# A change to a kernel

A Trainium2 kernel in raw Bass. Each change is traced through the code before it is run; then its result is given, and at the end why.

## The inputs

From the reference program:

~~~python
kernel_name = 'mk_flamingo_gated_d1_seqx_r4_15d10f'
~~~

The reference program's inputs, by name, type and shape:

~~~text
x: float32 [8, 100, 1024]
ctx_4096: float32 [8, 361, 1024]
g_xattn: float32 [1]
g_ffn: float32 [1]
L0_xattn_Wq: float32 [1024, 4096]
L0_xattn_Wk: float32 [1024, 1024]
L0_xattn_Wv: float32 [1024, 1024]
L0_xattn_Wo: float32 [4096, 1024]
L0_xattn_q_norm_w: float32 [128]
L0_xattn_k_norm_w: float32 [128]
L0_ffn_router_w: float32 [8, 1024]
L0_ffn_router_b: float32 [8]
L0_ffn_A: float32 [8, 16, 1024]
L0_ffn_Bm: float32 [8, 1024, 16]
~~~

## The kernel

This version passes the check below. Parts that the changes do not touch are left out, as marked.

~~~python
from contextlib import ExitStack
import numpy as np
import concourse.bass as bass
from concourse import mybir
F32 = mybir.dt.float32
F32R = mybir.dt.float32r
U32 = mybir.dt.uint32
ACT = mybir.ActivationFunctionType
ALU = mybir.AluOpType
AX = mybir.AxisListType
P = 128
B = 8
NQ = 100
# ... lines 14 to 17 left out
C = D // P
HD = 128
H = 32
G = 8
R = H // G
HALVES = 2
GH = G // HALVES
KT = 4
ROWS = [121, 120, 120, NQ]
OFF = [0, 121, 241, NC]
RMAX = max(ROWS)
QW = R * NQ
KW = GH * HD
STAGES = HALVES * B
TH = 2
TB = B // TH
TW = TB * NQ
E = 8
ER = 128
AE = ER + E
# ... lines 38 to 40 left out
def build(nc, x, ctxT, Wq, Wkv, Wo, AR, BmT, vecs, rows, out):
    with ExitStack() as ctx:
        def sem(name):
            return ctx.enter_context(nc.semaphore(name))
        def sb(stack, name, shape, dt=F32):
            return stack.enter_context(nc.sbuf_tensor(name, shape, dt))
        xnT_d = nc.dram_tensor("xnT_d", [B, P, C, NQ], F32).ap()
        q_d = nc.dram_tensor("q_d", [G, P, B, QW], F32).ap()
# ... lines 49 to 78 left out
        w_hi = sb(bst, "w_hi", [P, C, 2 * KW], F32R)
        w_lo = sb(bst, "w_lo", [P, C, 2 * KW], F32R)
# ... lines 81 to 83 left out
        with ExitStack() as a2:
# ... lines 85 to 89 left out
            qo = sb(a2, "qo", [P, B, R, NQ])
            sq = sb(a2, "sq", [P, TH, TW])
        with ExitStack() as b2:
# ... lines 93 to 99 stand in the diff
            k_n = sb(b2, "k_n", [P, KT, HD])
            kT_hi = sb(b2, "kT_hi", [P, NKE], F32R)
            kT_lo = sb(b2, "kT_lo", [P, NKE], F32R)
            v_hi = sb(b2, "v_hi", [P, KT, HD], F32R)
            v_lo = sb(b2, "v_lo", [P, KT, HD], F32R)
            pr = sb(b2, "pr", [P, 2, R, NK])
            pT_hi = sb(b2, "pT_hi", [P, KT, QW], F32R)
            pT_lo = sb(b2, "pT_lo", [P, KT, QW], F32R)
            ao = sb(b2, "ao", [P, 2, QW])
        with ExitStack() as c2:
# ... lines 110 to 128 left out
            hw = sb(c2, "hw", [P, ER])
            hwT = sb(c2, "hwT", [P, NQ])
# ... lines 131 to 148 stand in the diff
        tanh_done = sem("tanh_done")
        cffn_done = sem("cffn_done")
# ... lines 151 to 159 left out
        xt_lo_done = sem("xt_lo_done")
        xnT_stored = sem("xnT_stored")
# ... lines 162 to 169 left out
        ms_done = sem("ms_done")
        rqt_done = sem("rqt_done")
# ... lines 172 to 177 stand in the diff
        kv_hi_done = sem("kv_hi_done")
        kv_lo_done = sem("kv_lo_done")
        k_proj_done = sem("k_proj_done")
        v_proj_done = sem("v_proj_done")
        k_raw_done = sem("k_raw_done")
        ksq_done = sem("ksq_done")
        v_raw_done = sem("v_raw_done")
# ... lines 185 to 201 left out
        exp_done = sem("exp_done")
# ... lines 203 to 205 left out
        pT_hi_done = sem("pT_hi_done")
        pT_lo_done = sem("pT_lo_done")
        pv_done = sem("pv_done")
        ao_done = sem("ao_done")
        ao_stored = [sem("ao_stored0"), sem("ao_stored1")]
        wo_in = [sem("wo_in0"), sem("wo_in1")]
        wo_hi_done = sem("wo_hi_done")
        wo_lo_done = sem("wo_lo_done")
        wo_used = sem("wo_used")
# ... lines 215 to 243 left out
        def later(n, k):
            return not isinstance(n, int) or n >= k
# ... lines 246 to 256 left out
        def projects(s):
            return not isinstance(s, int) or s + 1 < STAGES
# ... lines 259 to 264 left out
        def wstage(c):
            flat = kv_raw[:].rearrange("p t k -> p (t k)")
            return flat[:, (c % 2) * 2 * KW:(c % 2 + 1) * 2 * KW]
# ... lines 268 to 270 left out
        def _(sp):
# ... lines 272 to 299 left out
            def load_kv(n, t):
                if later(n, 1):
                    sp.wait_ge(kv_lo_done, 4 * (n - 1) + t + 1)
                dst = kv_raw[:, t, 0:C * ROWS[t]]
                if t < KT - 1:
                    cols = slice(C * OFF[t], C * (OFF[t] + ROWS[t]))
                    src = ctxT[n % B, :, cols] if isinstance(n, int) else \
                        ctxT[bass.ds(n % B, 1), :, cols].rearrange("o p k -> p (o k)")
                else:
                    src = xnT_d[n % B].rearrange("p c k -> p (c k)") if isinstance(n, int) else \
                        xnT_d[bass.ds(n % B, 1)].rearrange("o p c k -> p (o c k)")
                sp.dma_start(dst, src).then_inc(kv_in[t], 16)
            sp.wait_ge(w_lo_done, C)
            sp.wait_ge(xnT_stored, 16 * B)
# ... lines 314 to 318 left out
            def load_q(s, j, half):
# ... lines 320 to 322 left out
                else:
                    sp.wait_ge(qo_stored, 16 * G)
                if isinstance(s, int):
                    src = q_d[half * GH + j, :, s % B]
                else:
                    src = q_d[half * GH + j, :, bass.ds(s - B * half, 1)].rearrange("p o q -> p (o q)")
                sp.dma_start(q_raw[:], src).then_inc(q_in, 16)
            def store_attn(s, j):
                u = 4 * s + j
                sp.wait_ge(ao_done, u + 1)
                dst = at_d[s, j] if isinstance(s, int) else at_d[bass.ds(s, 1), j].rearrange("o p q -> p (o q)")
                sp.dma_start(dst, ao[:, j % 2]).then_inc(ao_stored[j % 2], 16)
# ... lines 335 to 338 left out
            def chunk(th, nh, gp, k):
                m = 16 * th + 8 * nh + 2 * gp + k
                if later(m, 2):
                    sp.wait_ge(wo_lo_done, 2 * m - 2)
                if isinstance(gp, int):
                    g = 2 * gp + k
                    wsrc = Wo[nh, g]
                    asrc = at_g[g // GH, TB * th:TB * th + TB, g % GH].rearrange("b p q -> p b q")
                else:
# ... lines 348 to 372 stand in the diff
                    if j >= 1:
                        store_attn(s, j - 1)
# ... lines 375 to 382 stand in the diff
                sp.dma_start(xr[0:NQ, t % 2], x[t]).then_inc(xr_in[t % 2], 16)
# ... lines 384 to 399 stand in the diff
                t = c // 4
                chunk(1, c // G, c % G // 2, c % 2)
# ... lines 402 to 416 left out
        def _(pool):
# ... lines 418 to 438 left out
            def key_rms(n, par):
                for t in range(KT):
# ... lines 441 to 446 left out
                    pool.tensor_tensor(rk[:, par, t, :], msk[:, t, :], mhalf[:, 0:GH], ALU.pow).then_inc(rk_done, 1)
# ... lines 448 to 458 left out
        def _(pe):
            def three(o, lh, ll, rh, rl, start, stop):
                pe.matmul(o, lh, rh, start=start, stop=False)
                pe.matmul(o, lh, rl, start=False, stop=False)
                return pe.matmul(o, ll, rh, start=False, stop=stop)
            pe.wait_ge(pool_consts, 5)
            for b in range(B):
# ... lines 466 to 468 left out
                for c in range(C):
                    bank = ps[4 + 2 * (b % 2) + c // 4]
                    mm = pe.transpose(bank[:, (c % 4) * NQ:(c % 4 + 1) * NQ], xa[0:NQ, b, c * P:(c + 1) * P],
                                      ident[0:NQ, 0:NQ])
                mm.then_inc(xt_done, 1)
            def squares(h, th, i):
# ... lines 475 to 477 left out
                for b in range(TB):
                    mm = pe.matmul(ps[4 + i % 2][0:NQ, TB * th + b:TB * th + b + 1],
                                   sq[:, th, b * NQ:(b + 1) * NQ], ones[:], start=True, stop=True)
                mm.then_inc(ss_done, 1)
            def queries(g):
                for i in range(R):
                    h = 4 * g + i
                    pe.wait_ge(wq_lo_done, h + 1)
                    for th in range(TH):
                        if isinstance(g, int) and g == 0 and i == 0:
                            pe.wait_ge(xt_lo_done, TB * (th + 1))
# ... lines 489 to 491 left out
                        for c in range(C):
                            mm = three(o, wq_hi[:, i % 2, c], wq_lo[:, i % 2, c],
                                       xT_hi[:, c, th * TW:(th + 1) * TW], xT_lo[:, c, th * TW:(th + 1) * TW],
                                       c == 0, c == C - 1)
                        mm.then_inc(q_done, 1)
                        if th == 0 and later(h, 1):
                            squares(h - 1, 1, i + 1)
                        if th == 1:
                            squares(h, 0, i)
            queries(0)
# ... lines 502 to 507 stand in the diff
                if n == 0:
                    pe.wait_ge(kv_lo_done, v + 1)
                    if later(v, 1):
                        pe.wait_ge(ksq_done, v)
# ... lines 512 to 519 stand in the diff
                if n == 3:
                    mm.then_inc(k_proj_done, 1)
                if n == 7:
                    mm.then_inc(v_proj_done, 1)
            def turn_keys(u):
# ... lines 525 to 530 stand in the diff
                mm.then_inc(kt_done, 1)
            def scores(u, i, last=False):
                if i == 0:
# ... lines 534 to 556 stand in the diff
                pe.wait_ge(pT_lo_done, 4 * u + t + 1)
                if t == 0:
                    pe.wait_ge(v_lo_done, u + 1)
                    if later(u, 1):
                        pe.wait_ge(ao_done, u)
                r = ROWS[t]
                mm = three(ps[BPV][:, 0:QW], v_hi[0:r, t], v_lo[0:r, t], pT_hi[0:r, t], pT_lo[0:r, t],
                           t == 0, t == KT - 1)
                if t == KT - 1:
                    mm.then_inc(pv_done, 1)
            def slot(s, j, half, attend, project):
                u = 4 * s + j
                prev = attend and later(u, 1)
                par = (j + 1) % 2
                nhalf = 1 if isinstance(s, int) and s == B - 1 else half
# ... lines 572 to 586 stand in the diff
                    c_(0)
                if attend:
                    turn_keys(u)
                if prev:
                    turn_probs(u - 1, par, 0)
                if new_weights:
# ... lines 593 to 622 left out
            for j in range(KT):
                slot(-1, j, 0, False, True)
            pe.wait_ge(rq_done, H)
# ... lines 626 to 647 stand in the diff
                pe.wait_ge(oT_act, m)
            def turn_out(t):
                e, prev = experts_bank(t), bank_user(t)
                if t % TB == 0:
                    accumulators_free(t // TB + 1, 0)
# ... lines 653 to 655 left out
                for c in range(C):
                    mm = pe.transpose(ps[e + c // 4][0:NQ, (c % 4) * P:(c % 4 + 1) * P],
                                      oT[t // TB][:, c, (t % TB) * NQ:(t % TB + 1) * NQ], ident[:])
                mm.then_inc(t1_done, 1)
            def turn_y(t):
# ... lines 661 to 664 left out
                for c in range(C):
                    mm = pe.transpose(ps[e + 2 + c // 4][:, (c % 4) * NQ:(c % 4 + 1) * NQ],
                                      y[0:NQ, t % 2, c * P:(c + 1) * P], ident[0:NQ, 0:NQ])
                mm.then_inc(t2_done, 1)
            def low_rank(t):
# ... lines 670 to 673 left out
                for c in range(C):
                    mm = pe.matmul(ps[experts_bank(t)][0:NQ, 0:AE], yT[:, t % 2, c], ar[:, c],
                                   start=(c == 0), stop=(c == C - 1))
                mm.then_inc(ae_done, 1)
# ... lines 678 to 680 left out
            def up(t):
                pe.wait_ge(hwT_done, t + 1)
# ... lines 683 to 698 stand in the diff
                    accumulators_free(1, c // G)
                chunk(1, c // G, c % G // 2, c % 2, first=c % G == 0, last=c % G == G - 1,
                      between=(lambda: up(t - 1)) if c % 4 == 0 and t else None)
                (turn_out, turn_y, low_rank, turn_h)[c % 4](t)
            up(TB - 1)
            a, b = TB, TB + 1
# ... lines 705 to 725 left out
        def _(act):
            act.wait_ge(consts_in, 32)
            act.activation(gates_t[:], rowc[:, 0:2], ACT.Tanh).then_inc(tanh_done, 1)
            def wq_split(g, i):
# ... lines 730 to 733 left out
                act.activation(wq_hi[:, k], wq_raw[:, k], ACT.Copy).then_inc(wq_hi_done, 1)
            wq_split(0, 0)
            wq_split(0, 1)
            for b in range(B):
                act.wait_ge(xt_done, b + 1)
                for n in range(2):
                    ins = act.activation(xT_raw[:, b, 4 * n:4 * n + 4].rearrange("p c q -> p (c q)"),
                                         ps[4 + 2 * (b % 2) + n][:, 0:4 * NQ], ACT.Copy)
# ... lines 742 to 756 stand in the diff
                    for th in range(TH):
                        act.wait_ge(q_done, 2 * h + th + 1)
                        if later(h, 1):
                            act.wait_ge(ss_done, 2 * (h - 1) + th + 1)
                        act.activation(sq[:, th], ps[2 * (i % 2) + th][:, 0:TW], ACT.Square).then_inc(sq_done, 1)
# ... lines 762 to 769 stand in the diff
            queries(G - 1)
            def kv_split(n, t):
                w = 4 * n + t
                act.wait_ge(kv_in[t], 16 * (n + 1))
                if later(w, 4):
                    act.wait_ge(v_proj_done, w - 3)
                act.activation(kv_hi[:, t, :, 0:ROWS[t]], raw_tile(t), ACT.Copy).then_inc(kv_hi_done, 1)
# ... lines 777 to 779 left out
            def q_split(u):
                act.wait_ge(q_in, 16 * (u + 1))
                if later(u, 1):
                    act.wait_ge(s_done, 4 * u)
                act.activation(q_hi[:], q_raw[:], ACT.Copy).then_inc(q_hi_done, 1)
            def chunk_weights(th, nh, gp, k):
                m = 16 * th + 8 * nh + 2 * gp + k
# ... lines 787 to 795 stand in the diff
            def slot(s, j, par, half, attend, project):
                u, v = 4 * s + j, 4 * s + 4 + j
# ... lines 798 to 804 stand in the diff
                    if i == 0 and later(u, 2):
# ... lines 806 to 825 stand in the diff
                        p_split(0)
                        p_split(1)
                    exps(0)
                    if prev:
                        p_split(2)
                if project:
                    act.wait_ge(k_proj_done, v + 1)
                    if j == 0 and later(s, 1):
                        act.wait_ge(kn_done, 4 * s)
                    act.activation(k_raw[:, 1 - par, j], ps[BK][:, 0:KW], ACT.Copy).then_inc(k_raw_done, 1)
                    if later(v, 1):
                        act.wait_ge(ssk_done, v)
                    act.activation(ksq[:], ps[BK][:, 0:KW], ACT.Square, scale=float(HD) ** -0.5).then_inc(ksq_done, 1)
# ... lines 839 to 844 left out
                if prev:
                    act.wait_ge(pv_done, u)
                    if later(u, 3):
                        act.wait_ge(ao_stored[1 - j % 2], 16 * (2 * s + (-1, 0, 0, 1)[j]))
                    act.activation(ao[:, 1 - j % 2], ps[BPV][:, 0:QW], ACT.Copy).then_inc(ao_done, 1)
                if splits(s, j):
                    kv_split(s + 1 if j == 0 else s + 2, (j + 3) % 4)
                if attend:
                    act.wait_ge(v_raw_done, 4 * s + 4)
                    if prev:
                        act.wait_ge(pv_done, u)
# ... lines 856 to 863 stand in the diff
                        act.wait_ge(v_lo_done, 4 * s)
                    act.activation(v_raw[:, 1 - par, j], ps[BV][:, 0:KW], ACT.Copy).then_inc(v_raw_done, 1)
            for j in range(KT):
                slot(-1, j, 1, 0, False, True)
            q_split(0)
            stages(act, lambda s, par, half: [slot(s, j, par, half, True, projects(s)) for j in range(GH)])
# ... lines 870 to 879 stand in the diff
                    act.activation(oT[th][:, 4 * nh + n], ps[n][:, 0:TW], ACT.Copy).then_inc(oT_act, 1)
            def turned_y(t):
# ... lines 882 to 884 left out
                for n in range(2):
                    act.activation(yT[:, t % 2, 4 * n:4 * n + 4].rearrange("p c q -> p (c q)"), ps[experts_bank(t) + 2 + n][:, 0:4 * NQ],
                                   ACT.Copy).then_inc(yT_done, 1)
# ... lines 888 to 892 left out
            def turned_h(t):
                act.wait_ge(t3_done, t + 1)
# ... lines 895 to 908 stand in the diff
                    turned_h(t - 1)
                if n < 2 * G:
                    chunk_weights(1, n // G, n % G // 2, n % 2)
# ... lines 912 to 928 left out
        def _(dve):
# ... lines 930 to 934 left out
            def wq_split(k, h):
                dve.wait_ge(wq_hi_done, h + 1)
                dve.tensor_tensor(wq_lo[:, k], wq_raw[:, k], wq_hi[:, k], ALU.subtract).then_inc(wq_lo_done, 1)
# ... lines 938 to 947 left out
            def latent_split(b):
                dve.wait_ge(xt_hi_done, b + 1)
                dve.tensor_tensor(xT_lo[:, :, b * NQ:(b + 1) * NQ], xT_raw[:, b], xT_hi[:, :, b * NQ:(b + 1) * NQ],
                                  ALU.subtract).then_inc(xt_lo_done, 1)
            stats(0)
            for b in range(B):
# ... lines 954 to 957 left out
                dve.tensor_scalar(xa[0:NQ, b], xa[0:NQ, b], mv[0:NQ, b, 0:1], rstd[0:NQ, b, 1:2],
                                  ALU.subtract, ALU.mult).then_inc(xn_done, 1)
                if b == 1:
                    wq_split(0, 0)
                    wq_split(1, 1)
# ... lines 963 to 972 stand in the diff
                    dve.wait_ge(rqt_done, h - 3)
                dve.tensor_scalar(ms[0:NQ, i % R], ps[4 + i % 2][0:NQ, 0:B], 1.0 / HD, RMS_EPS,
                                  ALU.mult, ALU.add).then_inc(ms_done, 1)
            def keep_rms(h, i):
                dve.wait_ge(rqt_done, h + 1)
                dst = rq[0:NQ, h] if isinstance(h, int) else rq[0:NQ, bass.ds(h, 1)].rearrange("p o b -> p (o b)")
                dve.tensor_scalar(dst, rqt[0:NQ, i % R], 1.0, None, ALU.mult).then_inc(rq_done, 1)
            def queries(g):
                for i in range(R):
                    h = 4 * g + i
                    for th in range(TH):
# ... lines 984 to 991 left out
                        if th == 0 and later(h, 1):
                            mean_squares(h - 1, i + 3)
                        if th == 1 and later(h, 2):
                            keep_rms(h - 2, i + 2)
# ... lines 996 to 1003 stand in the diff
            queries(G - 1)
            mean_squares(H - 1, R - 1)
            keep_rms(H - 2, R - 2)
            def kv_split(w, t):
                dve.wait_ge(kv_hi_done, w + 1)
                dve.tensor_tensor(kv_lo[:, t, :, 0:ROWS[t]], raw_tile(t), kv_hi[:, t, :, 0:ROWS[t]],
                                  ALU.subtract).then_inc(kv_lo_done, 1)
# ... lines 1011 to 1013 left out
            def normalise_keys(s, j, par):
# ... lines 1015 to 1019 left out
                dve.tensor_tensor(k_n[:], k_raw[:, par, :, j * HD:(j + 1) * HD],
                                  rk[:, par, :, j:j + 1].to_broadcast([P, KT, HD]), ALU.mult).then_inc(kn_done, 1)
            def q_split(u):
                dve.wait_ge(q_hi_done, u + 1)
                dve.tensor_tensor(q_lo[:], q_raw[:], q_hi[:], ALU.subtract).then_inc(q_lo_done, 1)
            def query_scales(s, j, half):
                u = 4 * s + j
                if later(u, 1):
                    dve.wait_ge(exp_done, 4 * u)
# ... lines 1029 to 1031 left out
                if isinstance(s, int):
                    src = rq[0:NQ, h0:h0 + R, s % B]
                else:
                    src = rq[0:NQ, h0:h0 + R, bass.ds(s - B * half, 1)].rearrange("p h o -> p (h o)")
                dve.tensor_scalar(rqs[0:NQ], src, 1.0, None, ALU.mult).then_inc(rqs_done, 1)
                dve.tensor_scalar(nrq[0:NQ], src, -1.0, None, ALU.mult).then_inc(nrq_done, 1)
# ... lines 1038 to 1048 stand in the diff
            def slot(s, j, par, half, attend, project):
                u, v, w = 4 * s + j, 4 * s + 4 + j, 4 * s + 7 + j
# ... lines 1051 to 1058 stand in the diff
                    dve.tensor_reduce(mx[0:NQ, i:i + 1], ps[sbank(i, not project)][0:NQ, 0:NK], AX.X, ALU.max).then_inc(mx_done, 1)
                    if i == 0:
                        dve.wait_ge(nrq_done, u + 1)
                        dve.wait_ge(rqs_done, u + 1)
                    dve.wait_ge(mx_done, a + 1)
                    dve.tensor_tensor(nm[0:NQ, i:i + 1], mx[0:NQ, i:i + 1], nrq[0:NQ, i:i + 1], ALU.mult).then_inc(nm_done, 1)
                def scale(i):
                    a = 4 * u + i
                    dve.wait_ge(exp_done, a + 1)
                    dve.reciprocal(rr[0:NQ, i:i + 1], rs[0:NQ, i:i + 1]).then_inc(rr_done, 1)
# ... lines 1069 to 1090 stand in the diff
                    if j + 1 < GH:
                        normalise_keys(s, j + 1, par)
                    if prev:
                        p_split(1)
                    maxima(0)
# ... lines 1096 to 1101 left out
                if project:
                    dve.wait_ge(ksq_done, v + 1)
# ... lines 1104 to 1106 left out
                if attend and project:
# ... lines 1108 to 1113 left out
                    scale(3)
                if splits(s, j):
                    kv_split(w, (j + 3) % 4)
                if attend:
                    dve.wait_ge(v_hi_done, u + 1)
# ... lines 1119 to 1126 stand in the diff
            normalise_keys(0, 0, 0)
            stages(dve, lambda s, par, half: [slot(s, j, par, half, True, projects(s)) for j in range(GH)])
# ... lines 1129 to 1136 stand in the diff
                    dve.tensor_copy(oT[th][:, 4 * nh + n], ps[n][:, 0:TW]).then_inc(oT_dve, 1)
            def residual(t):
                dve.wait_ge(t1_done, t + 1)
# ... lines 1140 to 1149 left out
            def norm(t):
# ... lines 1151 to 1154 left out
                dve.tensor_scalar(y[0:NQ, t % 2], x1[0:NQ, t % 3], mv[0:NQ, t, 0:1], mv2[0:NQ, t, 1:2],
                                  ALU.subtract, ALU.mult).then_inc(y_done, 1)
# ... lines 1157 to 1188 left out
            def final(t):
# ... lines 1190 to 1193 left out
                    dve.wait_ge(x2_stored[t % 2], 16 * (t // 2))
                for n in range(2):
# ... lines 1196 to 1209 stand in the diff
                if c % 4 == 1:
                    residual(t)
                if c % 4 == 3:
                    route_top(t)
                if n < 2 * G:
# ... lines 1215 to 1269 left out
~~~

## The check

Each version is built for the chip and then run in the instruction-level simulator with its race detector on. The run must end, and the outputs must be finite and agree with the reference within bounds. A version can fail by a data race, a semaphore race, a deadlock, NaN or inf, wrong values, a read of memory that it has not written, or a refusal by the build. The simulator fills memory that was never written with NaN and refuses most reads of bytes that still belong to an earlier tile. The race detector takes semaphore waits and drains, with what follows from them, as order. Queue order serves between TensorE's matmuls and transposes, except in the row-tile case below; on another engine it does not order a compute instruction's write after an earlier compute instruction's read, whatever the distance. It also counts as data races, when nothing orders them, two engines on one PSUM bank and 32-partition quadrant, reads included; two matmuls from different row tiles of one tiling mode into one bank and quadrant; and two Pool instructions in which different Q7 cores both read or both write the same 16 partitions, the cores being counted from each operand's start partition. A wait on an engine's compute instruction covers its earlier compute instructions. Most reads of SBUF or PSUM bytes last written under another tensor's name are refused, padding included.

## Change 1, to the kernel above

~~~diff
--- before.py
+++ after.py
@@ -93,7 +93,7 @@
             k_raw = sb(b2, "k_raw", [P, 2, KT, KW])
             v_raw = sb(b2, "v_raw", [P, 2, KT, KW])
             ksq = sb(b2, "ksq", [P, KW])
-            w_raw = sb(b2, "w_raw", [P, 2, 2 * KW])
+            w_raw = sb(b2, "w_raw", [P, 4, KW])
             q_raw = sb(b2, "q_raw", [P, QW])
             q_hi = sb(b2, "q_hi", [P, QW], F32R)
             q_lo = sb(b2, "q_lo", [P, QW], F32R)
@@ -131,18 +131,23 @@
             x2 = sb(c2, "x2", [P, 2, D])
         bst.close()
         c1 = ctx.enter_context(ExitStack())
-        wo_raw = sb(c1, "wo_raw", [P, 2, R, 512])
-        at_raw = sb(c1, "at_raw", [P, 2, TB, QW])
         wo_hi = sb(c1, "wo_hi", [P, 2, R, 512], F32R)
         wo_lo = sb(c1, "wo_lo", [P, 2, R, 512], F32R)
         at_hi = sb(c1, "at_hi", [P, 2, TB, QW], F32R)
         at_lo = sb(c1, "at_lo", [P, 2, TB, QW], F32R)
+        at_raw1 = sb(c1, "at_raw1", [P, TB, QW])
+        wo_raw0 = sb(c1, "wo_raw0", [P, R, 512])
+        at_raw0 = sb(c1, "at_raw0", [P, TB, QW])
+        wo_raw1 = sb(c1, "wo_raw1", [P, R, 512])
+        wo_raw, at_raw = (wo_raw0, wo_raw1), (at_raw0, at_raw1)
         oT1 = sb(c1, "oT1", [P, C, TW])
         oT = (oT0, oT1)
         ps = [ctx.enter_context(nc.psum_tensor(f"bank{i}", [P, 512], F32)) for i in range(8)]
         BK, BV, BS, BPT, BPV, BKT = 0, 1, (2, 3), (4, 5), 6, 7
         def sbank(i, last):
-            return (BS + (BK, BV))[i] if last else BS[i % 2]
+            return (BPT[0], BKT)[i % 2] if last else BS[i % 2]
+        def ptbank(t, last):
+            return BPT[1] if last else BPT[t % 2]
         consts_in = sem("consts_in")
         pool_consts = sem("pool_consts")
         wqk_done = sem("wqk_done")
@@ -172,6 +177,7 @@
         rq_done = sem("rq_done")
         pad_done = sem("pad_done")
         w_in = [sem("w_in0"), sem("w_in1")]
+        w2_in = [sem(f"w2_in{i}") for i in range(4)]
         w_hi_done = sem("w_hi_done")
         w_lo_done = sem("w_lo_done")
         kv_in = [sem(f"kv_in{t}") for t in range(KT)]
@@ -348,25 +354,33 @@
                     wsrc = Wo[nh, bass.ds(2 * gp + k, 1)].rearrange("o p i n -> p (o i) n")
                     asrc = at_g[bass.ds(gp // 2, 1), TB * th:TB * th + TB, bass.ds(gp % 2 * 2 + k, 1)]\
                         .rearrange("h b o p q -> p (h b o) q")
-                sp.dma_start(wo_raw[:, k], wsrc).then_inc(wo_in[k], 16)
-                sp.dma_start(at_raw[:, k], asrc).then_inc(wo_in[k], 16)
+                sp.dma_start(wo_raw[k][:], wsrc).then_inc(wo_in[k], 16)
+                sp.dma_start(at_raw[k][:], asrc).then_inc(wo_in[k], 16)
             def stage(s, par, half):
                 for j in range(GH):
                     if j == 0 and isinstance(s, int) and s == B - 1:
-                        for c in range(C):
-                            if c >= 2:
-                                sp.wait_ge(w_lo_done, C + c - 1)
-                            sp.dma_start(w_raw[:, c % 2], Wkv[1, :, c]).then_inc(w_in[c % 2], 16)
+                        for n in range(2 * C):
+                            if n >= 4:
+                                sp.wait_ge(w_lo_done, C + n - 3)
+                            cols = slice(n // C * KW, (n // C + 1) * KW)
+                            sp.dma_start(w_raw[:, n % 4], Wkv[1, :, n % C, cols]).then_inc(w2_in[n % 4], 16)
                     if splits(s, 1):
                         load_kv(s + 2, j)
-                    if isinstance(s, int) and s == STAGES - 1 and j == 0:
-                        sp.wait_ge(v_proj_done, 4 * STAGES)
+                    if isinstance(s, int) and s == STAGES - 2 and j == 1:
+                        sp.wait_ge(kv_lo_done, 4 * STAGES)
                         sp.wait_ge(ao_stored[0], 32 * (B + TB))
                         sp.wait_ge(ao_stored[1], 32 * (B + TB))
                         chunk(0, 0, 0, 0)
-                        chunk(0, 0, 0, 1)
                     if j + 1 < GH:
                         load_q(s, j + 1, half)
+                        if not projects(s):
+                            if j == 0:
+                                sp.wait_ge(v_proj_done, 4 * STAGES)
+                            chunk(0, 0, j, 1)
+                            chunk(0, 0, j + 1, 0)
+                    elif not projects(s):
+                        chunk(0, 0, j, 1)
+                        chunk(0, 1, 0, 0)
                     elif projects(s):
                         last_of_half = isinstance(s, int) and s == B - 1
                         load_q(s + 1, 0, 1 if last_of_half else half)
@@ -375,8 +389,7 @@
                     elif later(s, 1):
                         store_attn(s - 1, GH - 1)
             stages(sp, stage)
-            chunk(0, 0, 1, 0)
-            chunk(0, 0, 1, 1)
+            chunk(0, 1, 0, 1)
             sp.wait_ge(ao_done, 4 * STAGES)
             sp.dma_start(at_d[STAGES - 1, GH - 1], ao[:, 1]).then_inc(ao_stored[1], 16)
             def load_x(t):
@@ -384,16 +397,13 @@
             def store(t):
                 sp.wait_ge(x2_done, 2 * t + 2)
                 sp.dma_start(out[t], x2[0:NQ, t % 2]).then_inc(x2_stored[t % 2], 16)
-            with sp.Fori(2, G // 2) as gp:
-                chunk(0, 0, gp, 0)
-                chunk(0, 0, gp, 1)
             sp.wait_ge(ao_stored[0], 16 * 2 * STAGES)
             sp.wait_ge(ao_stored[1], 16 * 2 * STAGES)
             sp.dma_start(ar[:], AR).then_inc(ffn_in, 16)
             sp.dma_start(bm[:], BmT).then_inc(ffn_in, 16)
             load_x(0)
             load_x(1)
-            with sp.Fori(0, G // 2) as gp:
+            with sp.Fori(1, G // 2) as gp:
                 chunk(0, 1, gp, 0)
                 chunk(0, 1, gp, 1)
             for c in range(2 * G):
@@ -502,6 +512,22 @@
             with pe.Fori(1, G) as g:
                 queries(g)
             squares(H - 1, 1, R - 1)
+            def chunk_head(th, nh, gp, k, i, first=False, last=False):
+                m = 16 * th + 8 * nh + 2 * gp + k
+                if i == 0:
+                    pe.wait_ge(wo_lo_done, 2 * m + 2)
+                for n in range(4):
+                    mm = three(ps[n][:, 0:TW].rearrange("p (b q) -> p b q", b=TB),
+                               wo_hi[:, k, i, n * P:(n + 1) * P], wo_lo[:, k, i, n * P:(n + 1) * P],
+                               at_hi[:, k, :, i * NQ:(i + 1) * NQ], at_lo[:, k, :, i * NQ:(i + 1) * NQ],
+                               first and i == 0, last and i == R - 1)
+                if i == R - 1:
+                    mm.then_inc(wo_used, 1)
+            def chunk(th, nh, gp, k, first=False, last=False, between=None):
+                for i in range(R):
+                    chunk_head(th, nh, gp, k, i, first, last)
+                    if between and i == R // 2 - 1:
+                        between()
             def proj_chunk(s, j, half, n):
                 v = 4 * s + 4 + j
                 isv, cc = n // 4, 2 * (n % 4)
@@ -512,8 +538,8 @@
                 if n == 4 and later(v, 1):
                     pe.wait_ge(v_raw_done, v)
                 for c in (cc, cc + 1):
-                    if j == 0 and isv == 0:
-                        pe.wait_ge(w_lo_done, C * half + c + 1)
+                    if j == 0 and (half or not isv):
+                        pe.wait_ge(w_lo_done, C * (half + isv) + c + 1)
                     mm = three(ps[BV if isv else BK][:, 0:KW], kv_hi[:, j, c], kv_lo[:, j, c],
                                w_hi[:, c, isv * KW:(isv + 1) * KW], w_lo[:, c, isv * KW:(isv + 1) * KW],
                                c == 0, c == C - 1)
@@ -525,6 +551,8 @@
                 pe.wait_ge(kn_done, u + 1)
                 if later(u, 1):
                     pe.wait_ge(kT_lo_done, u)
+                if isinstance(u, int) and u > 4 * (STAGES - 1):
+                    pe.wait_ge(exp_done, 4 * u)
                 for t in range(KT):
                     r = ROWS[t] + (NKE - NK if t == KT - 1 else 0)
                     mm = pe.transpose(ps[BKT][:, OFF[t]:OFF[t] + r], k_n[0:r, t, :], ident[0:r, 0:r])
@@ -534,23 +562,20 @@
                     pe.wait_ge(kT_lo_done, u + 1)
                     pe.wait_ge(q_lo_done, u + 1)
                 a = 4 * u + i
-                if last and u > 4 * (STAGES - 1):
-                    pe.wait_ge(exp_done, a - 3)
-                elif last and i >= 2:
-                    pe.wait_ge(v_raw_done, u)
-                    pe.wait_ge(ksq_done, u)
-                elif later(a, 2):
+                if later(a, 2):
                     pe.wait_ge(exp_done, a - 1)
                 three(ps[sbank(i, last)][0:NQ, 0:NKE], q_hi[:, i * NQ:(i + 1) * NQ], q_lo[:, i * NQ:(i + 1) * NQ],
                       kT_hi[:], kT_lo[:], True, True).then_inc(s_done, 1)
-            def turn_probs(u, par, t):
+            def turn_probs(u, par, t, last=False):
                 if t == 0:
                     pe.wait_ge(p_done, 4 * u + 4)
                 a = 4 * u + t
-                if later(a, 2):
+                if last:
+                    pe.wait_ge(pT_lo_done, a)
+                elif later(a, 2):
                     pe.wait_ge(pT_lo_done, a - 1)
                 for i in range(R):
-                    mm = pe.transpose(ps[BPT[t % 2]][0:ROWS[t], i * NQ:(i + 1) * NQ],
+                    mm = pe.transpose(ps[ptbank(t, last)][0:ROWS[t], i * NQ:(i + 1) * NQ],
                                       pr[0:NQ, par, i, OFF[t]:OFF[t] + ROWS[t]], ident[0:NQ, 0:NQ])
                 mm.then_inc(pt_done, 1)
             def values(u, t):
@@ -572,15 +597,48 @@
                 def c_(n):
                     if project:
                         proj_chunk(s, j, nhalf, n)
+                if attend and not project and j == 0:
+                    turn_keys(u)
+                    turn_probs(u - 1, par, 0, True)
+                    scores(u, 0, True)
+                    values(u - 1, 0)
+                    scores(u, 1, True)
+                    pe.wait_ge(v_raw_done, 4 * STAGES)
+                    pe.wait_ge(ksq_done, 4 * STAGES)
+                    pe.wait_ge(exp_done, 4 * u)
+                    for i in range(R):
+                        chunk_head(0, 0, 0, 0, i, first=True)
+                        if i < 3:
+                            turn_probs(u - 1, par, i + 1, True)
+                        if i < 2:
+                            scores(u, i + 2, True)
+                            values(u - 1, i + 1)
+                    values(u - 1, 3)
+                    return
                 if attend and not project:
+                    def x_(n):
+                        chunk_head(0, 0, j - 1 + n // 4, 1 - n // 4, n % 4)
                     turn_keys(u)
-                    for i in range(R):
-                        scores(u, i, last=True)
-                    for t in range(KT + 1):
-                        if t < KT:
-                            turn_probs(u - 1, par, t)
-                        if t:
-                            values(u - 1, t - 1)
+                    turn_probs(u - 1, par, 0, True)
+                    x_(0)
+                    scores(u, 0, True)
+                    values(u - 1, 0)
+                    x_(1)
+                    scores(u, 1, True)
+                    turn_probs(u - 1, par, 1, True)
+                    x_(2)
+                    scores(u, 2, True)
+                    values(u - 1, 1)
+                    turn_probs(u - 1, par, 2, True)
+                    x_(3)
+                    scores(u, 3, True)
+                    values(u - 1, 2)
+                    turn_probs(u - 1, par, 3, True)
+                    x_(4)
+                    values(u - 1, 3)
+                    x_(5)
+                    x_(6)
+                    x_(7)
                     return
                 new_weights = isinstance(s, int) and s == B - 1 and j == 0
                 if not new_weights:
@@ -626,22 +684,9 @@
             stages(pe, lambda s, par, half: [slot(s, j, half, True, projects(s)) for j in range(GH)])
             last = 4 * STAGES - 1
             for t in range(KT):
-                turn_probs(last, 1, t)
-                if t:
-                    values(last, t - 1)
-            values(last, KT - 1)
-            def chunk(th, nh, gp, k, first=False, last=False, between=None):
-                m = 16 * th + 8 * nh + 2 * gp + k
-                pe.wait_ge(wo_lo_done, 2 * m + 2)
-                for i in range(R):
-                    for n in range(4):
-                        mm = three(ps[n][:, 0:TW].rearrange("p (b q) -> p b q", b=TB),
-                                   wo_hi[:, k, i, n * P:(n + 1) * P], wo_lo[:, k, i, n * P:(n + 1) * P],
-                                   at_hi[:, k, :, i * NQ:(i + 1) * NQ], at_lo[:, k, :, i * NQ:(i + 1) * NQ],
-                                   first and i == 0, last and i == R - 1)
-                    if between and i == R // 2 - 1:
-                        between()
-                mm.then_inc(wo_used, 1)
+                turn_probs(last, 1, t, True)
+                chunk_head(0, 0, 3, 1, t, last=True)
+                values(last, t)
             def accumulators_free(th, nh):
                 m = 2 * (2 * th + nh)
                 pe.wait_ge(oT_dve, m)
@@ -683,16 +728,14 @@
                 e = experts_bank(t) + 2
                 pe.matmul(ps[e][0:NQ, :], hwT[:], bm[:, 0:512], start=True, stop=True)
                 pe.matmul(ps[e + 1][0:NQ, :], hwT[:], bm[:, 512:1024], start=True, stop=True).then_inc(y2_done, 1)
-            for nh in range(2):
-                if nh:
-                    accumulators_free(0, nh)
-                chunk(0, nh, 0, 0, first=True)
-                chunk(0, nh, 0, 1)
-                with pe.Fori(1, G // 2 - 1) as gp:
-                    chunk(0, nh, gp, 0)
-                    chunk(0, nh, gp, 1)
-                chunk(0, nh, G // 2 - 1, 0)
-                chunk(0, nh, G // 2 - 1, 1, last=True)
+            accumulators_free(0, 1)
+            chunk(0, 1, 0, 0, first=True)
+            chunk(0, 1, 0, 1)
+            with pe.Fori(1, G // 2 - 1) as gp:
+                chunk(0, 1, gp, 0)
+                chunk(0, 1, gp, 1)
+            chunk(0, 1, G // 2 - 1, 0)
+            chunk(0, 1, G // 2 - 1, 1, last=True)
             for c in range(2 * G):
                 t = c // 4
                 if c % G == 0:
@@ -742,15 +785,19 @@
                 ins.then_inc(xt_raw_done, 1)
                 act.wait_ge(xt_raw_done, b + 1)
                 act.activation(xT_hi[:, :, b * NQ:(b + 1) * NQ], xT_raw[:, b], ACT.Copy).then_inc(xt_hi_done, 1)
-            def w_split(c, half):
-                act.wait_ge(w_in[c % 2], 16 * (C // 2 * half + c // 2 + 1))
-                if half == 0:
-                    if c == 0:
-                        act.wait_ge(xt_lo_done, B)
-                        act.wait_ge(xnT_stored, 16 * B)
-                elif c == 0:
+            def w_split(c):
+                act.wait_ge(w_in[c % 2], 16 * (c // 2 + 1))
+                if c == 0:
+                    act.wait_ge(xt_lo_done, B)
+                    act.wait_ge(xnT_stored, 16 * B)
+                act.activation(w_hi[:, c], wstage(c), ACT.Copy).then_inc(w_hi_done, 1)
+            def w2_split(n):
+                act.wait_ge(w2_in[n % 4], 16 * (n // 4 + 1))
+                if n == 0:
+                    act.wait_ge(k_proj_done, 4 * B)
+                if n == C:
                     act.wait_ge(v_proj_done, 4 * B)
-                act.activation(w_hi[:, c], wstage(c) if half == 0 else w_raw[:, c % 2], ACT.Copy).then_inc(w_hi_done, 1)
+                act.activation(w_hi[:, n % C, n // C * KW:(n // C + 1) * KW], w_raw[:, n % 4], ACT.Copy).then_inc(w_hi_done, 1)
             def queries(g):
                 for i in range(R):
                     h = 4 * g + i
@@ -762,8 +809,8 @@
                     if not isinstance(g, int) or h + 2 < H:
                         wq_split(g, i + 2)
                     if isinstance(g, int) and g == 0:
-                        w_split(2 * i, 0)
-                        w_split(2 * i + 1, 0)
+                        w_split(2 * i)
+                        w_split(2 * i + 1)
             queries(0)
             with act.Fori(1, G - 1) as g:
                 queries(g)
@@ -787,9 +834,9 @@
                 act.wait_ge(wo_in[k], 32 * (8 * th + 4 * nh + gp + 1))
                 if later(m, 2):
                     act.wait_ge(wo_used, m - 1)
-                act.activation(wo_hi[:, k], wo_raw[:, k], ACT.Copy).then_inc(wo_hi_done, 1)
+                act.activation(wo_hi[:, k], wo_raw[k][:], ACT.Copy).then_inc(wo_hi_done, 1)
             def chunk_heads(k):
-                act.activation(at_hi[:, k], at_raw[:, k], ACT.Copy).then_inc(wo_hi_done, 1)
+                act.activation(at_hi[:, k], at_raw[k][:], ACT.Copy).then_inc(wo_hi_done, 1)
             def chunk(th, nh, gp, k):
                 chunk_weights(th, nh, gp, k)
                 chunk_heads(k)
@@ -798,7 +845,7 @@
                 prev = attend and later(u, 1)
                 def p_split(t):
                     act.wait_ge(pt_done, 4 * (u - 1) + t + 1)
-                    act.activation(pT_hi[0:ROWS[t], t], ps[BPT[t % 2]][0:ROWS[t], 0:QW], ACT.Copy).then_inc(pT_hi_done, 1)
+                    act.activation(pT_hi[0:ROWS[t], t], ps[ptbank(t, not project)][0:ROWS[t], 0:QW], ACT.Copy).then_inc(pT_hi_done, 1)
                 def exps(i):
                     a = 4 * u + i
                     act.wait_ge(nm_done, a + 1)
@@ -806,20 +853,30 @@
                         act.wait_ge(pt_done, 4 * (u - 1))
                     act.activation(pr[0:NQ, j % 2, i], ps[sbank(i, not project)][0:NQ, 0:NK], ACT.Exp, bias=nm[0:NQ, i:i + 1],
                                    scale=rqs[0:NQ, i:i + 1], accum_out=rs[0:NQ, i:i + 1]).then_inc(exp_done, 1)
+                new_weights = isinstance(s, int) and s == B - 1 and j == 0
+                if new_weights:
+                    for n in range(4):
+                        w2_split(n)
                 if attend:
                     act.wait_ge(kt_done, u + 1)
                     act.activation(kT_hi[:], ps[BKT][:, 0:NKE], ACT.Copy).then_inc(kT_hi_done, 1)
-                if isinstance(s, int) and s == B - 1 and j == 0:
-                    for c in range(C):
-                        w_split(c, 1)
+                if new_weights:
+                    for n in range(4, 2 * C):
+                        w2_split(n)
                 if attend and not project:
-                    exps(0)
+                    p_split(0)
+                    if j == 0:
+                        exps(0)
+                        act.wait_ge(v_proj_done, 4 * STAGES)
+                    chunk_weights(0, 0, j, 0)
+                    if j:
+                        exps(0)
+                    chunk_heads(0)
                     exps(1)
+                    p_split(1)
                     exps(2)
-                    p_split(0)
+                    p_split(2)
                     exps(3)
-                    p_split(1)
-                    p_split(2)
                     p_split(3)
                 if attend and project:
                     if prev:
@@ -856,8 +913,8 @@
                     act.activation(v_hi[:], v_raw[:, par, :, j * HD:(j + 1) * HD], ACT.Copy).then_inc(v_hi_done, 1)
                     if j + 1 < GH or projects(s):
                         q_split(u + 1)
-                if attend and not project and 1 <= j < 3:
-                    chunk(0, 0, 0, j - 1)
+                if attend and not project:
+                    chunk(0, 0, j, 1)
                 if project:
                     act.wait_ge(v_proj_done, v + 1)
                     if j == 0 and later(s, 1):
@@ -870,10 +927,11 @@
             last = 4 * STAGES - 1
             for t in range(KT):
                 act.wait_ge(pt_done, 4 * last + t + 1)
-                act.activation(pT_hi[0:ROWS[t], t], ps[BPT[t % 2]][0:ROWS[t], 0:QW], ACT.Copy).then_inc(pT_hi_done, 1)
-            act.wait_ge(pv_done, last + 1)
-            act.wait_ge(ao_stored[1], 16 * (2 * STAGES - 1))
-            act.activation(ao[:, 1], ps[BPV][:, 0:QW], ACT.Copy).then_inc(ao_done, 1)
+                act.activation(pT_hi[0:ROWS[t], t], ps[ptbank(t, True)][0:ROWS[t], 0:QW], ACT.Copy).then_inc(pT_hi_done, 1)
+                if t == 0:
+                    chunk_weights(0, 1, 0, 0)
+                if t == 1:
+                    chunk_heads(0)
             def accumulators(th, nh):
                 act.wait_ge(wo_used, 16 * th + 8 * nh + 8)
                 for n in (2, 3):
@@ -895,14 +953,16 @@
                 if t >= 1:
                     act.wait_ge(y2_done, t)
                 act.activation(hwT[:], ps[experts_bank(t) + 1][:, 0:NQ], ACT.Copy).then_inc(hwT_done, 1)
-            for nh in range(2):
-                with act.Fori(1, G // 2) as gp:
-                    chunk(0, nh, gp, 0)
-                    chunk(0, nh, gp, 1)
-                chunk(nh, 1 - nh, 0, 0)
-                accumulators(0, nh)
-                if nh == 0:
-                    chunk(0, 1, 0, 1)
+            accumulators(0, 0)
+            act.wait_ge(pv_done, last + 1)
+            act.wait_ge(ao_stored[1], 16 * (2 * STAGES - 1))
+            act.activation(ao[:, 1], ps[BPV][:, 0:QW], ACT.Copy).then_inc(ao_done, 1)
+            chunk(0, 1, 0, 1)
+            with act.Fori(1, G // 2) as gp:
+                chunk(0, 1, gp, 0)
+                chunk(0, 1, gp, 1)
+            chunk(1, 0, 0, 0)
+            accumulators(0, 1)
             for c in range(2 * G):
                 t, n = c // 4, c + 1
                 if c % 4 == 0 and t:
@@ -963,10 +1023,13 @@
                 if b >= 1:
                     latent_split(b - 1)
             latent_split(B - 1)
-            def w_split(c, half):
-                dve.wait_ge(w_hi_done, C * half + c + 1)
-                src = wstage(c) if half == 0 else w_raw[:, c % 2]
-                dve.tensor_tensor(w_lo[:, c], src, w_hi[:, c], ALU.subtract).then_inc(w_lo_done, 1)
+            def w_split(c):
+                dve.wait_ge(w_hi_done, c + 1)
+                dve.tensor_tensor(w_lo[:, c], wstage(c), w_hi[:, c], ALU.subtract).then_inc(w_lo_done, 1)
+            def w2_split(n):
+                dve.wait_ge(w_hi_done, C + n + 1)
+                cols = slice(n // C * KW, (n // C + 1) * KW)
+                dve.tensor_tensor(w_lo[:, n % C, cols], w_raw[:, n % 4], w_hi[:, n % C, cols], ALU.subtract).then_inc(w_lo_done, 1)
             def mean_squares(h, i):
                 dve.wait_ge(ss_done, 2 * h + 2)
                 if later(h, 4):
@@ -996,8 +1059,8 @@
                     if not isinstance(g, int) or h + 2 < H:
                         wq_split(i % 2, h + 2)
                     if isinstance(g, int) and g == 0:
-                        w_split(2 * i, 0)
-                        w_split(2 * i + 1, 0)
+                        w_split(2 * i)
+                        w_split(2 * i + 1)
             queries(0)
             with dve.Fori(1, G - 1) as g:
                 queries(g)
@@ -1038,11 +1101,11 @@
             def chunk_weights(th, nh, gp, k):
                 m = 16 * th + 8 * nh + 2 * gp + k
                 dve.wait_ge(wo_hi_done, 2 * m + 1)
-                dve.tensor_tensor(wo_lo[:, k], wo_raw[:, k], wo_hi[:, k], ALU.subtract).then_inc(wo_lo_done, 1)
+                dve.tensor_tensor(wo_lo[:, k], wo_raw[k][:], wo_hi[:, k], ALU.subtract).then_inc(wo_lo_done, 1)
             def chunk_heads(th, nh, gp, k):
                 m = 16 * th + 8 * nh + 2 * gp + k
                 dve.wait_ge(wo_hi_done, 2 * m + 2)
-                dve.tensor_tensor(at_lo[:, k], at_raw[:, k], at_hi[:, k], ALU.subtract).then_inc(wo_lo_done, 1)
+                dve.tensor_tensor(at_lo[:, k], at_raw[k][:], at_hi[:, k], ALU.subtract).then_inc(wo_lo_done, 1)
             def chunk(th, nh, gp, k):
                 chunk_weights(th, nh, gp, k)
                 chunk_heads(th, nh, gp, k)
@@ -1051,8 +1114,8 @@
                 prev = attend and later(u, 1)
                 def p_split(t):
                     dve.wait_ge(pT_hi_done, 4 * (u - 1) + t + 1)
-                    dve.tensor_tensor(pT_lo[0:ROWS[t], t], ps[BPT[t % 2]][0:ROWS[t], 0:QW], pT_hi[0:ROWS[t], t],
-                                      ALU.subtract).then_inc(pT_lo_done, 1)
+                    dve.tensor_tensor(pT_lo[0:ROWS[t], t], ps[ptbank(t, not project)][0:ROWS[t], 0:QW],
+                                      pT_hi[0:ROWS[t], t], ALU.subtract).then_inc(pT_lo_done, 1)
                 def maxima(i):
                     a = 4 * u + i
                     dve.wait_ge(s_done, a + 1)
@@ -1069,22 +1132,37 @@
                     dve.wait_ge(rr_done, a + 1)
                     dve.tensor_scalar(pr[0:NQ, j % 2, i], pr[0:NQ, j % 2, i], rr[0:NQ, i:i + 1], None,
                                       ALU.mult).then_inc(p_done, 1)
+                new_weights = isinstance(s, int) and s == B - 1 and j == 0
+                if new_weights:
+                    for n in range(4):
+                        w2_split(n)
                 if attend:
                     query_scales(s, j, half)
                     dve.wait_ge(kT_hi_done, u + 1)
                     dve.tensor_tensor(kT_lo[:], ps[BKT][:, 0:NKE], kT_hi[:], ALU.subtract).then_inc(kT_lo_done, 1)
-                if isinstance(s, int) and s == B - 1 and j == 0:
-                    for c in range(C):
-                        w_split(c, 1)
+                if new_weights:
+                    for n in range(4, 2 * C):
+                        w2_split(n)
                 if attend and not project:
-                    for i in range(R):
-                        maxima(i)
+                    p_split(0)
+                    if j == 0:
+                        maxima(0)
+                    chunk_weights(0, 0, j, 0)
+                    if j:
+                        maxima(0)
+                    chunk_heads(0, 0, j, 0)
                     if j + 1 < GH:
                         normalise_keys(s, j + 1, par)
-                    for t in range(KT):
-                        p_split(t)
-                    for i in range(R):
-                        scale(i)
+                    maxima(1)
+                    p_split(1)
+                    scale(0)
+                    maxima(2)
+                    p_split(2)
+                    scale(1)
+                    maxima(3)
+                    p_split(3)
+                    scale(2)
+                    scale(3)
                 if attend and project:
                     if prev:
                         p_split(0)
@@ -1119,8 +1197,8 @@
                     dve.tensor_tensor(v_lo[:], v_raw[:, par, :, j * HD:(j + 1) * HD], v_hi[:], ALU.subtract).then_inc(v_lo_done, 1)
                     if j + 1 < GH or projects(s):
                         q_split(u + 1)
-                if attend and not project and 1 <= j < 3:
-                    chunk(0, 0, 0, j - 1)
+                if attend and not project:
+                    chunk(0, 0, j, 1)
             for j in range(KT):
                 slot(-1, j, 1, 0, False, True)
             q_split(0)
@@ -1129,8 +1207,12 @@
             last = 4 * STAGES - 1
             for t in range(KT):
                 dve.wait_ge(pT_hi_done, 4 * last + t + 1)
-                dve.tensor_tensor(pT_lo[0:ROWS[t], t], ps[BPT[t % 2]][0:ROWS[t], 0:QW], pT_hi[0:ROWS[t], t],
+                dve.tensor_tensor(pT_lo[0:ROWS[t], t], ps[ptbank(t, True)][0:ROWS[t], 0:QW], pT_hi[0:ROWS[t], t],
                                   ALU.subtract).then_inc(pT_lo_done, 1)
+                if t == 0:
+                    chunk_weights(0, 1, 0, 0)
+                if t == 1:
+                    chunk_heads(0, 1, 0, 0)
             def accumulators(th, nh):
                 dve.wait_ge(wo_used, 16 * th + 8 * nh + 8)
                 for n in (0, 1):
@@ -1196,14 +1278,13 @@
                     dve.scalar_tensor_tensor(out=x2[0:NQ, t % 2, n * 512:(n + 1) * 512], in0=ps[experts_bank(t) + 2 + n][0:NQ, :],
                                              scalar=cffn[0:NQ], in1=x1[0:NQ, t % 3, n * 512:(n + 1) * 512],
                                              op0=ALU.mult, op1=ALU.add).then_inc(x2_done, 1)
-            for nh in range(2):
-                with dve.Fori(1, G // 2) as gp:
-                    chunk(0, nh, gp, 0)
-                    chunk(0, nh, gp, 1)
-                chunk(nh, 1 - nh, 0, 0)
-                accumulators(0, nh)
-                if nh == 0:
-                    chunk(0, 1, 0, 1)
+            accumulators(0, 0)
+            chunk(0, 1, 0, 1)
+            with dve.Fori(1, G // 2) as gp:
+                chunk(0, 1, gp, 0)
+                chunk(0, 1, gp, 1)
+            chunk(1, 0, 0, 0)
+            accumulators(0, 1)
             for c in range(2 * G):
                 t, n = c // 4, c + 1
                 where = (1, n // G, n % G // 2, n % 2)
~~~

### Trace

1. Hunks in order.
 - `w_raw` goes from [P,2,2*KW] to [P,4,KW], the same bytes.
 - The `c1` tensors are reordered. `wo_raw` and `at_raw` each become two tensors.
 - `sbank` (last) now gives banks 4 and 7, and the new `ptbank` (last) gives bank 5.
 - `w2_in[4]` is new.
 - SP: 16 half-width weight loads replace 8. The first Wo chunk load moves to s=STAGES-2, j=1. Further chunk loads go into stage STAGES-1.
 - PE: `chunk_head` is hoisted, V waits are added for half 1, and last-stage slots interleave chunk heads in banks 0-3. The tail shrinks.
 - ACT and DVE: `w2_split`, reordered last-stage slots and tails.

2. Weight reload. Stage B-1, j=0 loads pieces n=0..15 into slot n%4. From n=4, SP waits `w_lo_done` ≥ C+n-3. At n=4 that is 9, the increment of piece 0 (C+0+1). At n=15 it is 20, piece 11. `w2_in[n % 4]` is awaited at 16*(n//4+1): 16 for n=0 and 64 for n=15, with one transfer in flight per semaphore. This closes.

3. Does writing w_hi collide with projections still running? ACT waits `k_proj_done` 4*B before the K columns and `v_proj_done` 4*B at n=C before the V columns. Pieces 0..7 touch columns 0..511 only, while late V matmuls read 512..1023. PE waits `w_lo_done` ≥ C*(half+isv)+c+1: K c=0 waits 9, V c=7 waits 24. Both match the DVE increments. For half 0, V skips the wait, but the K group of the same slot waited for 8. This closes.

4. PSUM in the last stage, u=60..63.
 - Scores use banks 4 and 7, probabilities 5, values 6, Wo accumulators 0-3.
 - Bank 4 held probabilities of t=2 for the previous slots. `turn_probs(u - 1, par, 0, True)` waits `pT_lo_done` ≥ 4(u-1) before `scores(u, 0, True)`, so DVE has finished reading it.
 - Bank 7 holds kT. `scores` at i=0 waits `kT_lo_done` u+1, and i=1 follows. For u>60, `turn_keys` waits `exp_done` 4u, which covers the last score read there.
 - Banks 0 and 1 are freed by `v_raw_done` and `ksq_done` 64, banks 2 and 3 by `exp_done` 4u=240. No conflict.

5. Can the last stage deadlock?
 - Slot 0: PE issues keys, probs 0, score 0, values 0 and score 1, then needs `wo_lo_done` 2. DVE reaches chunk 0 after `p_split(0)` and `maxima(0)`. ACT needs `v_proj_done` 64, from the previous stage. SP has already loaded chunk 0.
 - SP j=0: `load_q`, then chunk m=1, then m=2, which waits `wo_lo_done` 2. DVE supplies it mid-slot.
 - Slot 1: `x_(0)` is m=1 and needs 4, from the end of DVE slot 0. `x_(4)` is m=2 and needs 6, from mid slot 1. ACT m=2 waits `wo_used` 1 and m=3 waits 2, reached by `x_(3)`.
 - Slot 3 ends with m=6. The tail heads use m=7 (2*3+1), and `wo_used` reaches 8 for `accumulators(0, 0)`. ACT's m=8 weights wait 7, already met.
 - SP m=4 in j=1 waits 6, and m=8 in j=3 waits 14. Each comes from a slot whose q load was issued earlier. No cycle.

6. `ao` stores: SP at s=14 waits both `ao_stored` at 32*12=384, the stores of stages 0..11. The half-0 chunks read heads g//GH of batches 0..3, stages 0..3 and 8..11. Covered.

7. Addresses of the new early load, in bytes per partition from the start of `c1`.
 - `wo_hi` 2*4*512*4 = 16384, `wo_lo` 16384, sum 32768.
 - `at_hi` 2*4*400*4 = 12800, `at_lo` 12800, sum 58368.
 - `at_raw1` 6400, sum 64768.
 - `wo_raw0` 8192 runs from 64768 to 72960. `at_raw0` runs to 79360.
 - `wo_raw1` runs to 87552 and `oT1` to 100352.
 `bst.close()` comes just before `c1` opens, so these bytes reuse those of `bst`. In it, `w_hi` is 8*1024*4 = 32768 and `w_lo` is 32768.

8. Which bytes of bst does `wo_raw0` meet? With w_hi at the bst base, w_lo ends at 65536, so `wo_raw0` begins 768 bytes inside it. Those are w_lo[:, 7, 832:1024], the V columns of the last c. If `kv_raw` (4*968*4 = 15488 bytes) follows at 65536..81024, the remainder of `wo_raw0` and all of `at_raw0` fit in it. That matches the guard `sp.wait_ge(kv_lo_done, 4 * STAGES)`. The lines just before w_hi and lines 81 to 83 are left out. A tensor of bst below w_hi would only push `w_lo` upward and enlarge the overlap.

9. Is w_lo dead when the load is issued? The guards at s=STAGES-2, j=1 are `kv_lo_done` ≥ 64 and the two `ao_stored` waits. `kv_lo_done` counts DVE splits. The last has w=4s+7+j=63 at s=14, j=0. Slots (14,1), (14,2) and (14,3) still project v=61, 62 and 63, since `projects(14)` is 15 < 16. Each runs `proj_chunk` n=7 with cc=6, and c=7 reads `w_lo[:, c, isv * KW:(isv + 1) * KW]`, columns 512..1023. The overlapped 192 columns are therefore read up to three more times.

10. Does anything else order that DMA after those reads? `chunk` adds `wo_lo_done` only for m≥2, and here m=0. The removed guard was `sp.wait_ge(v_proj_done, 4 * STAGES)` ahead of this load. It now stands at j=0 of stage 15, after the load, and protects only m=1 and later. SP's previous `load_q(s, 1)` depends on query work from an earlier slot, not on `v_proj_done` 64. PE reads and the DMA write of 768 bytes stay unordered.

11. Could padding hide the overlap? Every size before `wo_raw0` is a multiple of 256 bytes (16384, 12800, 6400), so ordinary alignment would not add 768. The other early operand, `at_raw0` at 72960..79360, lies inside kv_raw under the same layout. `at_raw1` and `wo_raw1` are loaded only after `v_proj_done` 64. ACT writes `wo_hi` over w_hi after the same wait, and DVE's `wo_lo` follows `wo_hi_done`. Only `wo_raw0` is exposed.

12. Weighing. PSUM banks, semaphore counts and queue progress close. The open fault is the m=0 Wo load writing the tail of w_lo while projections v=61..63 still need it, with no wait between. The race detector should report it at the write or at the next matmul read. Foreign bytes read by PE, or wrong V values, would be later faces of the same fault. The doubt left is the unprinted part of the bst layout. The forecast is a data race.

Verdict before the run: it fails with a data race (chance of passing: 30 in 100).

### Result

The version failed with a data race.

~~~text
RaceCondition: Single-core race (core 0)
WRITE(wo_raw0) without proper synchronization with prior op READ(w_lo) which is PE instruction #7263, but this WRITE is only synchronized with PE instructions through #7252. The current op is SDMA packets on HWDGE queue of SP (qSPDynamicHW) engines 0,1,2,3,4,5,6,7,8,9,10,11,12,13,14,15 (#260 on engine 0).
Prior Instruction I-5143 :  PE Matmult out=[dt.float32@bank1_set:[[512, 128], [1, 512]]] in=[dt.float32r@w_lo_set+7680:[[8192, 128], [1, 512]], dt.float32r@kv_hi_set+896:[[4096, 128], [1, 128]]] start_tensor_calc=False stop_tensor_calc=False tile_size=(128, 128) tile_position=(0, 0) 
Current Instruction I-670 :  SP DMACopy wait:S[ao_stored1]>=384 out=[dt.float32@wo_raw0_set:[[2048, 128], [1, 2048]]] in=[dt.float32@Wo_set:[[2048, 128], [1, 2048]]] queue=qSPDynamicHW mode=Copy oob_is_err=True cce_op=AluOpType.bypass single_packet=False ant_dge_precooked=True  update:S[wo_in0]+=16
~~~

## Trying a fix

Steps 9 and 10 found this fault. I-670 is the m=0 load into wo_raw0; I-5143 reads w_lo from 7*1024+512 = 7680. PE #7263 is the unordered read; #7252 bounds the existing ordering. A v_proj_done wait at stage 14, j=1 would block later q loads; stage 15 avoids that.

~~~diff
--- before.py
+++ after.py
@@ -367,6 +367,6 @@
                     if splits(s, 1):
                         load_kv(s + 2, j)
-                    if isinstance(s, int) and s == STAGES - 2 and j == 1:
-                        sp.wait_ge(kv_lo_done, 4 * STAGES)
+                    if isinstance(s, int) and s == STAGES - 1 and j == 0:
+                        sp.wait_ge(v_proj_done, 4 * STAGES)
                         sp.wait_ge(ao_stored[0], 32 * (B + TB))
                         sp.wait_ge(ao_stored[1], 32 * (B + TB))
~~~

The load now follows the last projection, so every read of w_hi, w_lo, `kv_hi` and `kv_lo` precedes it, whatever the hidden layout. The q load for stage 15, j=0 and the store of slot (14,2) are already issued, and projection 63 needs nothing later from SP, so no wait cycle appears. Chunk m=0 still arrives before the ACT and DVE work that needs it. The remaining risk is a second fault in the reordered last stage; a pass is likely. Chance of passing: 82 in 100.

The patched version passed the check.

The run confirms that the moved load closes the race and that no deadlock follows; the patched version was not run on a chip. The patch cures the fault: the address overlap stays, but all V projections now precede the DMA. It gives up the load's early place in stage 14, so its overlap with the last projections. The later `v_proj_done` wait in stage 15 at j=0 is now redundant. The try's claim that projection 63 needs nothing later from SP rested in part on left-out lines of the slots; the run, which ended, bears it out.

## Why change 1 failed

A DMA write over reused bytes needs a semaphore path from the earlier PE read. Before the change, `sp.wait_ge(v_proj_done, 4 * STAGES)` stood ahead of the first chunk's load and supplied it. The Trainium skill's overview agrees that engines are ordered only by semaphores, so a chip could read Wo data as weights (not run).

The trace in hindsight. Steps 7 to 10 decided it: the byte sum, the overlap and the wait left behind the load.

Step 9 is false in "therefore read up to three more times". The true count is four, v=60 to 63: the split for w=63 waits for `v_proj_done` 60, and of the reads of the overlapped columns `kv_lo_done` 64 covers only those through v=59. The read named has j=0, c=7 (offset 896 in `kv_hi`), and of these four only v=60 has j=0. Step 12 repeats the slip in "projections v=61..63".

Step 8 rested on a left-out layout (`w_hi` at the base, `kv_raw` next). The message settles that `wo_raw0` meets `w_lo`; the exact extent and the place of `kv_raw` stay unprinted, and the patched version depends on neither. Step 10's remark on `load_q` also rested on left-out lines.

To carry over. When a load into a reused region is issued earlier behind a narrower wait, add up where each new tensor begins and ends in bytes against the old tensors. Then check that the kept waits reach the last use, read or write, of every old tensor it touches.
